# A change to a kernel

A Trainium2 kernel in Tile. Each change is traced through the code before it is run; then its result is given, and at the end why.

## The kernel

This version passes the check below. Parts that the changes do not touch are left out, as marked.

~~~python
from collections import deque
from contextlib import ExitStack
import concourse.bass as bass
import concourse.tile as tile
from concourse import mybir
from concourse.masks import make_identity
from concourse._compat import with_exitstack
F32 = mybir.dt.float32
AF = mybir.ActivationFunctionType
ALU = mybir.AluOpType
AX = mybir.AxisListType
PSUM = bass.MemoryType.PSUM
@with_exitstack
def kernel_body(
    ctx: ExitStack,
# ... lines 16 to 24 left out
    ba: bass.AP,
# ... lines 26 to 30 left out
    c0: bass.AP,
    c1: bass.AP,
    c2: bass.AP,
    c3: bass.AP,
    f0: bass.AP,
    f1: bass.AP,
    f2: bass.AP,
    out: bass.AP,
):
    nc = tc.nc
    B, C, H, W = x.shape
    N = H * W
    CR = w1t.shape[1]
    F = 512
    NB = N // F
    NC = NB // 2
    R = C // 3
    STEPS = 16
    IMG = NB * STEPS
    LEAD = STEPS + 6
# ... lines 51 to 59 stand in the diff
    dens = ctx.enter_context(tc.tile_pool(name="dens", bufs=1))
    ps_sc = ctx.enter_context(tc.tile_pool(name="ps_sc", bufs=1, space=PSUM))
    ps_mx = ctx.enter_context(tc.tile_pool(name="ps_mx", bufs=1, space=PSUM))
    ps_acc = ctx.enter_context(tc.tile_pool(name="ps_acc", bufs=1, space=PSUM))
    ps_m = ctx.enter_context(tc.tile_pool(name="ps_m", bufs=1, space=PSUM))
    ctx.enter_context(tc.manual_schedule())
    def load(t, b, c):
        for s in range(2):
# ... lines 68 to 74 stand in the diff
        load(t, b, c)
        xi[what, b, c] = t
    def leave(b, c, what):
        free["xi"] += 1
        xi.pop((what, b, c))
    visit(0, 0, "st")
    visit(0, 1, "st")
    ident = const.tile([128, 128], F32, name="ident")
    make_identity(nc, ident)
    gavg = const.tile([128, 128], F32, name="gavg")
    gq = gavg.rearrange("p (s a b) -> p s a b", s=2, b=2)
    idq = ident.rearrange("p (s a b) -> p s a b", s=2, b=2)
    gs = const.tile([128, R // 2], F32, name="gs")
    nc.vector.tensor_tensor(gs, idq[:, 0, :, 0], idq[:, 0, :, 1], ALU.add)
    nc.vector.tensor_tensor(gs, gs, idq[:, 1, :, 0], ALU.add)
    nc.vector.tensor_tensor(gs, gs, idq[:, 1, :, 1], ALU.add)
    nc.vector.tensor_scalar(gs, gs, 0.25, None, ALU.mult)
    for s in range(2):
        for i in range(2):
            nc.vector.tensor_copy(gq[:, s, :, i], gs)
    slope = const.tile([128, 3], F32, name="slope")
    for i, a in enumerate((a1, a2, aa)):
        nc.scalar.dma_start(out=slope[:, i : i + 1], in_=a.partition_broadcast(128))
    nslope = const.tile([128, 3], F32, name="nslope")
    nc.vector.tensor_scalar(nslope, slope, -1.0, None, ALU.mult)
    w1r = const.tile([128, 3, 128], F32, name="w1r")
    w2r = const.tile([128, 3, 128], F32, name="w2r")
    wa_sb = const.tile([128, 3, C], F32, name="wa_sb")
    bq = const.tile([128, 2], F32, name="bq")
    bk = const.tile([128, 2], F32, name="bk")
    ba_row = const.tile([128, C], F32, name="ba_row")
    one_row = const.tile([128, 128], F32, name="one_row")
    for t in (w1r, w2r, bq, ba_row, one_row):
        nc.vector.memset(t, 0.0)
    nc.vector.memset(one_row[0:1], 1.0)
    nc.vector.memset(one_row[R : R + 1], 1.0)
    nc.vector.tensor_reduce(out=bk[:, 0:1], in_=ident[:, CR::32], axis=AX.X, op=ALU.add)
    for k in range(4):
        nc.scalar.dma_start(out=bq[32 * k : 32 * k + CR, 0:1], in_=b1.unsqueeze(1))
        nc.scalar.dma_start(out=bk[32 * k : 32 * k + CR, 0:1], in_=b2.unsqueeze(1))
    for t in (bq, bk):
        nc.vector.tensor_scalar(t[:, 1:2], t[:, 0:1], -1.0, None, ALU.mult)
    st = dens.tile([128, 6 * CR + 4 * C], F32, tag="z", name="stage")
    s1 = st[:, 0 : 3 * CR].rearrange("p (g o) -> p g o", g=3)
    s2 = st[:, 3 * CR : 6 * CR].rearrange("p (g o) -> p g o", g=3)
    sa = st[:, 6 * CR : 6 * CR + 3 * C].rearrange("p (g o) -> p g o", g=3)
    sb = st[:, 6 * CR + 3 * C :]
    for s in range(2):
        p = slice(R * s, R * s + R)
# ... lines 124 to 126 left out
        nc.scalar.dma_start(out=sb[R * s : R * s + 1], in_=ba.unsqueeze(0))
    for k in range(4):
        at = slice(32 * k, 32 * k + CR)
        nc.vector.tensor_copy(w1r[:, :, at], s1)
        p = slice(R * (k % 2), R * (k % 2) + R)
        nc.vector.tensor_copy(w2r[p, :, at], s2[p])
    for g in range(3):
        nc.vector.tensor_copy(
            wa_sb[:, g, :].rearrange("p (h r) -> p h r", h=3),
            sa[:, g, :].rearrange("p (r h) -> p h r", h=3),
        )
    for s in range(2):
        p = slice(R * s, R * s + 1)
        nc.vector.tensor_copy(
            ba_row[p].rearrange("p (h r) -> p h r", h=3),
            sb[p].rearrange("p (r h) -> p h r", h=3),
        )
    negmax = const.tile([128, 4, 128], F32, name="negmax")
    nc.gpsimd.memset(negmax, 0.0)
    mm = const.tile([128, 3, 24], F32, name="mm")
    cb = const.tile([128, 3, 10], F32, name="cb")
    ff = const.tile([128, 3, 9], F32, name="ff")
    for src, dst, at, n in (
        (m0, mm, 0, 3), (m1, mm, 3, 9), (m2, mm, 12, 9), (m3, mm, 21, 3),
        (c0, cb, 0, 3), (c1, cb, 3, 3), (c2, cb, 6, 3), (c3, cb, 9, 1),
        (f0, ff, 0, 3), (f1, ff, 3, 3), (f2, ff, 6, 3),
    ):
        for s in range(2):
            nc.scalar.dma_start(
                out=dst[R * s : R * s + R, :, at : at + n],
                in_=src.rearrange("(r g) i j -> r g (i j)", g=3),
            )
    wsp = const.tile([128, 3, 24], F32, name="wsp")
    tf = const.tile([128, 3, 9], F32, name="tf")
    la = const.tile([128, 3, 3], F32, name="la")
    lb = const.tile([128, 3, 3], F32, name="lb")
    lc = const.tile([128, 3, 9], F32, name="lc")
    sp = dens.tile([128, 6, 3, 24], F32, tag="s", name="sp")
    e = sp[:, 0]
    nc.vector.scalar_tensor_tensor(e, mm, -1.0, mm, ALU.mult, ALU.max)
    nc.scalar.activation(e, e, AF.Exp, scale=-1.0)
    d = sp[:, 1]
    nc.vector.tensor_scalar(d, e, 2.0, None, ALU.add)
    nc.vector.reciprocal(d, d)
    s = sp[:, 2]
    nc.vector.tensor_tensor(s, e, d, ALU.mult)
    z = sp[:, 3]
    nc.vector.tensor_tensor(z, s, s, ALU.mult)
    p = sp[:, 4]
    nc.vector.tensor_scalar(p, z, 1.0 / 15.0, None, ALU.mult)
    for k in (13.0, 11.0, 9.0, 7.0, 5.0, 3.0):
        nc.vector.scalar_tensor_tensor(p, p, 1.0 / k, z, ALU.add, ALU.mult)
    nc.vector.scalar_tensor_tensor(p, p, 1.0, s, ALU.add, ALU.mult)
    nc.vector.tensor_scalar(d, mm, 0.0, None, ALU.max)
    nc.vector.scalar_tensor_tensor(wsp, p, 2.0, d, ALU.mult, ALU.add)
    nc.scalar.activation(tf, ff, AF.Tanh)
    q = sp[:, 5, :, 0:3]
    nc.vector.tensor_copy(lb, cb[:, :, 3:6])
    for j in range(3):
        w1j = wsp[:, :, 3 + j : 12 : 3]
        nc.vector.tensor_tensor(
            lc[:, :, j::3], w1j, tf[:, :, j : j + 1].to_broadcast([128, 3, 3]), ALU.mult
        )
        nc.vector.tensor_tensor(
            q, w1j, cb[:, :, j : j + 1].to_broadcast([128, 3, 3]), ALU.mult
        )
        nc.vector.tensor_tensor(lb, lb, q, ALU.add)
        dst = q if j else la
        nc.vector.tensor_tensor(
            dst, w1j, wsp[:, :, j : j + 1].to_broadcast([128, 3, 3]), ALU.mult
# ... lines 197 to 208 stand in the diff
    late = []
    def job(parts, first=False):
        (jobs.appendleft if first else jobs.append)(parts)
    def request(kind, fn):
        loads.append((kind, fn))
    def run_due(t):
        todo = due.get(t, [])
        i = 0
# ... lines 217 to 223 stand in the diff
        now[0] = t
        run_due(t)
        while jobs and guest[0] <= t:
            parts = jobs.popleft()
            guest[0] = t + parts[-1][0]
            for k, fn, cost in parts:
                at(t + k, fn, cost)
            run_due(t)
        held = set()
        for kind, fn in list(loads):
            if free[kind] > 0 and kind not in held:
                loads.remove((kind, fn))
# ... lines 236 to 249 stand in the diff
    norms = {}
    def norm_stat(key, k, src):
        if key not in stats:
            stats[key] = small.tile(
                [128, 24, 6], F32, tag="st", bufs=3, name=f"st_{key[0]}_{key[1]}"
            )
        nc.vector.bn_stats(stats[key][:, k, :], src)
    def norm_end(key, n, t, then=None):
        nm = f"{key[0]}_{key[1]}"
        cell = {}
        def first():
            mv = cell["mv"] = small.tile([128, 2], F32, tag="mv", name=f"mv_{nm}")
            nc.vector.bn_aggr(mv, stats.pop(key)[:, 0:n, :])
            pm = cell["pm"] = ps_m.tile([128, 2, F], F32, tag="m", name=f"pm_{nm}")
            nc.tensor.matmul(pm[:, 0, 0:2], lhsT=gavg, rhs=mv, start=True, stop=True)
        def second():
            mv, pm = cell["mv"], cell["pm"]
            res = cell["res"] = small.tile([128, 2], F32, tag="nrm", bufs=4, name=f"nrm_{nm}")
            nc.vector.tensor_copy(res, pm[:, 0, 0:2])
            dv = small.tile([128, 2], F32, tag="dv", name=f"dv_{nm}")
            nc.vector.tensor_tensor(dv[:, 0:1], mv[:, 0:1], res[:, 0:1], ALU.subtract)
            nc.vector.tensor_tensor(dv[:, 0:1], dv[:, 0:1], dv[:, 0:1], ALU.mult)
            nc.vector.tensor_copy(dv[:, 1:2], dv[:, 0:1])
            nc.tensor.matmul(pm[:, 1, 0:2], lhsT=gavg, rhs=dv, start=True, stop=True)
        def third():
            res, pm = cell["res"], cell["pm"]
            ve = cell["ve"] = small.tile([128, 1], F32, tag="ve", name=f"ve_{nm}")
            nc.vector.tensor_tensor(ve, res[:, 1:2], pm[:, 1, 0:1], ALU.add)
            nc.vector.tensor_scalar(ve, ve, 1e-5, None, ALU.add)
            sq = cell["sq"] = small.tile([128, 1], F32, tag="sq", name=f"sq_{nm}")
            nc.scalar.activation(sq, ve, AF.Sqrt)
            at(now[0] + 1, fourth, 1.0)
        def fourth():
            res, ve, sq = cell["res"], cell["ve"], cell["sq"]
            rq = small.tile([128, 1], F32, tag="rq", name=f"rq_{nm}")
            nc.vector.reciprocal(rq, sq)
            nc.vector.tensor_tensor(rq, rq, ve, ALU.mult)
            nc.vector.tensor_tensor(rq, rq, sq, ALU.add)
            nc.vector.tensor_scalar(rq, rq, 0.5, None, ALU.mult)
# ... lines 289 to 308 stand in the diff
    def prelu(dst, src, nm, bias, nslope):
        n = 1
        for k in src.shape[1:]:
            n *= k
        parts = []
        for i in range(2):
            u = work.tile([128, 768], F32, tag=f"pr{i}", name=f"pr{i}_{nm}")
            parts.append(u)
        for u, sign, k in zip(parts, (1.0, -1.0), (0, 1)):
            u = u[bias[1], 0:n] if bias else u[:, 0:n]
            if len(src.shape) == 3:
                u = u.rearrange("p (a n) -> p a n", a=src.shape[1])
            if bias:
                nc.scalar.activation(
                    u, src, AF.Relu, bias=bias[0][bias[1], k : k + 1], scale=sign
                )
            else:
                nc.scalar.activation(u, src, AF.Relu, scale=sign)
        def last():
            for i, d in enumerate(dst):
                m = n // len(dst)
                a, c_ = (
                    u[bias[1] if bias else slice(0, 128), m * i : m * i + m] for u in parts
                )
                if len(d.shape) == 3:
                    a, c_ = (u.rearrange("p (a n) -> p a n", a=d.shape[1]) for u in (a, c_))
                nc.vector.scalar_tensor_tensor(d, c_, nslope, a, ALU.mult, ALU.add)
        return last
    def keys(b, c, what, done=None):
        t = xi[what, b, c]
        cell = {}
        def begin():
            if b not in kt:
                kt[b] = kpool.tile([128, N // 4], F32, tag="k", name=f"k_{b}")
# ... lines 343 to 354 stand in the diff
        job([(0, begin, 0.0), (1, lambda: cell["last"](), 0.7)])
    def queries(b, c, what, done=None):
        t = xi[what, b, c]
# ... lines 358 to 370 stand in the diff
            if done:
# ... lines 372 to 378 stand in the diff
            (0, begin, 0.0), (1, lambda: cell[0](), 0.7), (1, lambda: half(1), 0.0),
            (2, lambda: cell[1](), 0.7),
        ])
    def values(b, c, i, what, done=None):
        t = xi[what, b, c]
        cell = {}
        def begin():
            if (b, c) not in vt:
                v = vt[b, c] = vpool.tile([128, 2, 4, C + 1], F32, tag="v", name=f"v_{b}_{c}")
                nc.gpsimd.memset(v[:, :, :, C : C + 1], 1.0)
            v = vt[b, c]
            pv = ps_m.tile([128, 2, F], F32, tag="m", name=f"pv_{b}_{c}_{i}")
            for j in range(2):
                k = 2 * i + j
                for g in range(4):
                    for s in range(2):
                        p = slice(R * s, R * s + R)
# ... lines 396 to 402 stand in the diff
                [v[:, s, 2 * i : 2 * i + 2, 0:C] for s in range(2)],
                pv[:, :, 0 : 2 * C], f"v_{b}_{c}_{i}", None, nslope[:, 2:3],
            )
            if done:
                done()
        job([(0, begin, 0.0), (1, lambda: cell["last"](), 1.1)])
    rowmax = {}
    def tile_of(q, n, j):
        a = (n % 2) * 256 + (j % 2) * 128
        return q[:, j // 2, a : a + 128]
    def max_step(m):
        b, n, i = m // IMG, m % IMG // STEPS, m % STEPS
        if b >= B:
            return
        if i == 0:
            rowmax[b, n] = small.tile([128, 4, 4], F32, tag="rm", bufs=3, name=f"rm_{b}_{n}")
        j, k = divmod(i, 4)
        sc = ps_mx.tile([128, 2, F], F32, tag="mx", name=f"mx_{b}_{n}_{i}")
        for s in range(2):
            g = 2 * (k % 2) + s
            r = slice(32 * g, 32 * g + CR)
            u = (k // 2) * F
            nc.tensor.matmul(
                sc[:, s, :], lhsT=tile_of(qt[b, n // 2], n, j)[r], rhs=kt[b][r, u : u + F],
# ... lines 427 to 433 left out
    def max_end(b, n):
        rm = small.tile([128, 4], F32, tag="rn", name=f"rn_{b}_{n}")
        nm = negmax
        cell = {}
        def collect():
            nc.vector.tensor_reduce(
                out=rm, in_=rowmax.pop((b, n)), axis=AX.X, op=ALU.max, negate=True
            )
            nc.vector.tensor_copy(nm[:, :, CR::32], rm.unsqueeze(2).to_broadcast([128, 4, 4]))
        def turn():
            pt = cell["pt"] = ps_m.tile([128, 2, F], F32, tag="m", name=f"pt_{b}_{n}")
            for t in range(4):
                nc.tensor.transpose(pt[:, 0, t * 128 : (t + 1) * 128], nm[:, t, :], ident)
        def add():
            u = (n % 2) * 256
            q = qt[b, n // 2][:, :, u : u + 256]
            nc.vector.tensor_tensor(
                q, q, cell["pt"][:, 0, :].rearrange("p (s t) -> p s t", s=2), ALU.add
            )
        def begin():
            collect()
            job([(0, turn, 0.0), (1, add, 0.7)], first=True)
        at(now[0], begin, 0.4)
    ex = {}
    acc = {}
    xc = {}
# ... lines 460 to 466 stand in the diff
            r = slice(32 * g, 32 * g + CR + 1)
            k = (p // 2) * 128
            nc.tensor.matmul(
                sc[:, s, :], lhsT=kt[b][r, k : k + 128], rhs=qt[b, n // 2][r, :, u : u + 256],
                start=True, stop=True,
            )
        return lambda: nc.scalar.activation(e, sc, AF.Exp)
    def attend(t):
        b, n, p = t // IMG, t % IMG // STEPS, t % STEPS
        if p == 0:
            acc[b, n] = ps_acc.tile([128, 4, 256], F32, tag="acc", name=f"acc_{b}_{n}")
        a, e = acc[b, n], ex.pop(t)
        v = vt[b, 2 * (p // 8) + p % 2]
        for s in range(2):
            for j in range(4):
                nc.tensor.matmul(
                    a[:, j, 0 : C + 1], lhsT=e[:, s, j * 128 : j * 128 + 128],
                    rhs=v[:, s, p // 2 % 4, :],
                    start=p == 0 and s == 0 and j % 2 == 0, stop=p == STEPS - 1 and s == 1,
# ... lines 486 to 489 left out
    def finish(b, n, t):
        a = acc.pop((b, n))
        rc = small.tile([128, 4], F32, tag="rc", name=f"rc_{b}_{n}")
        o = work.tile([128, 2, 3, 2, R], F32, tag="o", name=f"o_{b}_{n}")
        cell = {}
        def evacuate():
            nc.vector.reciprocal(rc, a[:, :, C])
            for j in range(4):
                dst = o[:, j % 2, :, j // 2, :]
                src = a[:, j, 0:C].rearrange("p (g r) -> p g r", g=3)
                if j % 2:
                    nc.vector.tensor_scalar(dst, src, rc[:, j : j + 1], None, ALU.mult)
                else:
                    nc.scalar.activation(dst, src, AF.Copy, scale=rc[:, j : j + 1])
        def turn():
            po = cell["po"] = ps_m.tile([128, 4, 256], F32, tag="m", name=f"po_{b}_{n}")
            for k in range(2):
                for g in range(3):
                    nc.tensor.transpose(
# ... lines 509 to 648 stand in the diff
            for g in range(3):
                at(now[0] + 3 + 2 * g, lambda g=g: stat(g), 0.7)
        def stat(g):
            norm_stat((b, 0), 3 * c + g, xi["st", b, c][:, g, :])
            if g == 2:
                leave(b, c, "st")
                then()
        at(t, lambda: request("xi", begin))
    def use(b, c, what, t, k, q, v):
        left = [k + q + 2 * v]
        def done():
            left[0] -= 1
            if not left[0]:
# ... lines 662 to 669 stand in the diff
            if q:
                queries(b, c, what, done)
            if v:
                for i in range(2):
                    values(b, c, i, what, done)
        at(t, lambda: request("xi", begin))
    def prepare(b, t):
        seen = []
# ... lines 678 to 684 stand in the diff
        for c in range(NC):
            look(b, c, t + 4 + 12 * c, then)
        for c in (2, 3):
            use(b, c, "v", t + 112 + 6 * (c - 2), 0, 0, 1)
# ... lines 689 to 701 stand in the diff
        for g in range(3):
            norm_stat((0, 0), 3 * c + g, xi["st", 0, c][:, g, :])
        leave(0, c, "st")
    def settle():
# ... lines 706 to 712 stand in the diff
        settle()
    for m in range(LEAD):
        max_step(m)
        settle()
# ... lines 717 to 723 stand in the diff
        b = t // IMG
        if t % IMG == 0:
            within(b, t)
            if b + 1 < B:
                prepare(b + 1, t)
        now[0] = t
        run = scores(t + 1) if t + 1 < last else None
        max_step(t + LEAD)
        if run:
            run()
# ... lines 734 to 740 stand in the diff
    import numpy as _np
    import concourse.bacc as _bacc
    import concourse.tile as _tile
    from concourse import mybir as _mybir
    from concourse.bass_utils import run_bass_kernel_spmd as _run
    given = [
        ("x", inputs["x"]),
        ("w1t", inputs["L0_conv_w1"].T),
        ("b1", inputs["L0_conv_b1"]),
        ("a1", inputs["L0_conv_a1"]),
        ("w2t", inputs["L0_conv_w2"].T),
        ("b2", inputs["L0_conv_b2"]),
        ("a2", inputs["L0_conv_a2"]),
        ("wat", inputs["L0_conv_wa"].T),
        ("ba", inputs["L0_conv_ba"]),
        ("aa", inputs["L0_conv_aa"]),
    ]
    for name in ("m0", "m1", "m2", "m3", "b0", "b1", "b2", "b3", "f0", "f1", "f2"):
        given.append((f"den_{name}", inputs[f"L1_conv_{name}"]))
    nc = _bacc.Bacc("TRN2", target_bir_lowering=False, num_devices=1)
    arrays, args = {}, []
    for name, a in given:
        a = _np.ascontiguousarray(a)
        arrays[f"in_{name}_dram"] = a
        args.append(nc.dram_tensor(f"in_{name}_dram", a.shape, _mybir.dt.from_np(a.dtype), kind="ExternalInput").ap())
    shape, dtype = (inputs["x"].shape, "float32")
    dt = _mybir.dt.from_np(_np.dtype(dtype))
    args.append(nc.dram_tensor("out_0_dram", shape, dt, kind="ExternalOutput").ap())
# ... lines 769 to 772 left out
~~~

## The check

Each version is built for the chip and then run in the instruction-level simulator with its race detector on. The run must end, and the outputs must be finite and agree with the reference within bounds. A version can fail by a data race, a semaphore race, a deadlock, NaN or inf, wrong values, a read of memory that it has not written, or a refusal by the build. The simulator fills memory that was never written with NaN and refuses most reads of bytes that still belong to an earlier tile. Tile gives a tile its slot at its first write; tiles of one tag take their slots in the order in which the code first writes them, while other ready work may be reordered; a deadlock over slots is found when the kernel is built.

## Change 1, to the kernel above

~~~diff
--- before.py
+++ after.py
@@ -51,9 +51,10 @@
     xv = x.rearrange("b (r g) y z -> b r g (y z)", g=3)
     ov = out.rearrange("b (r g) y z -> b r g (y z)", g=3)
     const = ctx.enter_context(tc.tile_pool(name="const", bufs=1))
-    xpool = ctx.enter_context(tc.tile_pool(name="xpool", bufs=NC + 1))
+    xpool = ctx.enter_context(tc.tile_pool(name="xpool", bufs=3))
     xin = ctx.enter_context(tc.tile_pool(name="xin", bufs=2))
     vpool = ctx.enter_context(tc.tile_pool(name="vpool", bufs=NC + 2))
+    fold = ctx.enter_context(tc.tile_pool(name="fold", bufs=1))
     kpool = ctx.enter_context(tc.tile_pool(name="kpool", bufs=2))
     work = ctx.enter_context(tc.tile_pool(name="work", bufs=1))
     small = ctx.enter_context(tc.tile_pool(name="small", bufs=2))
@@ -68,7 +69,7 @@
             at = s * N // 2 + c * F
             nc.sync.dma_start(out=t[R * s : R * s + R], in_=xv[b, :, :, at : at + F])
     xi = {}
-    free = {"xi": 2, "xc": NC + 1, "z": 1}
+    free = {"xi": 2, "xc": 3, "z": 1}
     def visit(b, c, what):
         free["xi"] -= 1
         t = xin.tile([128, 3, F], F32, tag="xi", name=f"xi_{what}_{b}_{c}")
@@ -197,12 +198,21 @@
         )
         if j:
             nc.vector.tensor_tensor(la, la, q, ALU.add)
+    wx = const.tile([128, 3, 2, 3], F32, name="wx")
+    bx = const.tile([128, 2, 3, 2, 3], F32, name="bx")
+    nc.vector.tensor_copy(wx[:, :, 0, :], wsp[:, :, 0:3])
+    nc.vector.tensor_copy(wx[:, :, 1, :], la)
+    for i, k in enumerate((-0.5, 0.5)):
+        nc.vector.scalar_tensor_tensor(
+            bx[:, i, :, 0, :], wsp[:, :, 0:3], k, cb[:, :, 0:3], ALU.mult, ALU.add
+        )
+        nc.vector.scalar_tensor_tensor(bx[:, i, :, 1, :], la, k, lb, ALU.mult, ALU.add)
     due = {}
     now = [0]
     def at(t, fn, cost=0.0):
         due.setdefault(max(t, now[0]), []).append((fn, cost))
-    backlog = deque()
-    credit = [0.0]
+    credit = {"DVE": 0.0, "ACT": 0.0}
+    units = deque()
     jobs = deque()
     guest = [0]
     loads = deque()
@@ -217,7 +227,7 @@
         while i < len(todo):
             fn, cost = todo[i]
             fn()
-            credit[0] -= cost
+            credit["DVE"] -= cost
             i += 1
         due.pop(t, None)
     def work_off(t, rate):
@@ -236,14 +246,7 @@
                 fn()
             else:
                 held.add(kind)
-        credit[0] = min(credit[0] + rate, 2 * rate)
-        while backlog and credit[0] > 0:
-            fn, cost, kind = backlog[0]
-            if kind and not free[kind]:
-                break
-            backlog.popleft()
-            fn()
-            credit[0] -= cost
+        density_step(t, rate)
         while late:
             late.pop(0)()
     stats = {}
@@ -289,20 +292,66 @@
             nc.vector.reciprocal(res[:, 1:2], rq)
             norms[key] = res
             if key[1] == 1:
-                sh = small.tile([128, 2], F32, tag="sh", name=f"sh_{nm}")
+                nmr = small.tile([128, 1], F32, tag="nmr", name=f"nmr_{nm}")
                 nc.vector.scalar_tensor_tensor(
-                    sh[:, 0:1], rq, 0.5, res[:, 0:1], ALU.mult, ALU.add
-                )
-                nc.vector.scalar_tensor_tensor(
-                    sh[:, 1:2], rq, -0.5, res[:, 0:1], ALU.mult, ALU.add
-                )
-                norms[key] = res, sh
+                    nmr, res[:, 0:1], -1.0, res[:, 1:2], ALU.mult, ALU.mult
+                )
+                wn = small.tile([128, 3, 2, 3], F32, tag="wn", name=f"wn_{nm}")
+                nc.vector.tensor_scalar(wn, wx, res[:, 1:2], None, ALU.mult)
+                bn = small.tile([128, 2, 3, 2, 3], F32, tag="bn", name=f"bn_{nm}")
+                for i in range(2):
+                    nc.vector.scalar_tensor_tensor(
+                        bn[:, i].rearrange("p a b c -> p (a b c)"),
+                        wx.rearrange("p a b c -> p (a b c)"), nmr,
+                        bx[:, i].rearrange("p a b c -> p (a b c)"), ALU.mult, ALU.add,
+                    )
+                norms[key] = wn, bn
             if then:
                 then()
         at(t, lambda: job([(0, first, 0.4), (1, second, 0.8), (2, third, 0.4)]))
-    def normalise(b, c, what):
-        t, res = xi[what, b, c], norms[b, 0]
-        nc.gpsimd.tensor_scalar(t, t, res[:, 0:1], res[:, 1:2], ALU.subtract, ALU.mult)
+    wf = {}
+    def weights(b, then):
+        res = norms[b, 0]
+        cell = {}
+        def scale():
+            for k, src, n in (("q", w1r, 2), ("k", w2r, 1), ("v", wa_sb, 1)):
+                d = wf[k, b] = fold.tile(
+                    [128, 3, src.shape[2]], F32, tag=f"w{k}", bufs=n, name=f"w{k}_{b}"
+                )
+                nc.scalar.activation(d, src, AF.Copy, scale=res[:, 1:2])
+            mb = cell["mb"] = fold.tile([128, 128], F32, tag="mb", name=f"mb_{b}")
+            nc.vector.tensor_copy(mb, res[:, 0:1].to_broadcast([128, 128]))
+        def products():
+            pf = cell["pf"] = ps_m.tile([128, 2, F], F32, tag="m", name=f"pf_{b}")
+            p = slice(0, R)
+            for g in range(3):
+                nc.tensor.matmul(
+                    pf[:, 0, 0:2], lhsT=wf["q", b][p, g, :], rhs=res[p, 0:2],
+                    start=g == 0, stop=g == 2,
+                )
+            for g in range(3):
+                nc.tensor.matmul(
+                    pf[:, 0, 2:4], lhsT=wf["k", b][:, g, :], rhs=res[:, 0:2],
+                    start=g == 0, stop=g == 2,
+                )
+            for g in range(3):
+                nc.tensor.matmul(
+                    pf[:, 1, 0:C], lhsT=cell["mb"][p], rhs=wf["v", b][p, g, :],
+                    start=g == 0, stop=g == 2,
+                )
+        def offsets():
+            pf = cell["pf"]
+            for k, src, at_, n in (("bq", bq, 0, 2), ("bk", bk, 2, 1)):
+                d = wf[k, b] = fold.tile([128, 2], F32, tag=k, bufs=n, name=f"{k}_{b}")
+                nc.vector.tensor_tensor(
+                    d[:, 0:1], src[:, 0:1], pf[:, 0, at_ : at_ + 1], ALU.subtract
+                )
+                nc.vector.tensor_scalar(d[:, 1:2], d[:, 0:1], -1.0, None, ALU.mult)
+            d = wf["ba", b] = fold.tile([128, C], F32, tag="ba", name=f"ba_{b}")
+            nc.vector.tensor_tensor(d, ba_row, pf[:, 1, 0:C], ALU.subtract)
+            then()
+        at(now[0], scale, 0.3)
+        at(now[0] + 1, lambda: job([(0, products, 0.0), (1, offsets, 1.0)]))
     kt = {}
     vt = {}
     qt = {}
@@ -343,12 +392,12 @@
             pk = ps_m.tile([128, 2, F], F32, tag="m", name=f"pk_{b}_{c}")
             for g in range(3):
                 nc.tensor.matmul(
-                    pk[:, 0, :], lhsT=w2r[:, g, :], rhs=t[:, g, :], start=g == 0, stop=g == 2
+                    pk[:, 0, :], lhsT=wf["k", b][:, g, :], rhs=t[:, g, :], start=g == 0, stop=g == 2
                 )
             p = slice(64 * (c % 2), 64 * (c % 2) + 64)
             u = (c // 2) * F
             cell["last"] = prelu(
-                [kt[b][p, u : u + F]], pk[p, 0, :], f"k_{b}_{c}", (bk, p), nslope[p, 1:2]
+                [kt[b][p, u : u + F]], pk[p, 0, :], f"k_{b}_{c}", (wf["bk", b], p), nslope[p, 1:2]
             )
             if done:
                 done()
@@ -358,13 +407,13 @@
         every = slice(0, 128)
         cell = {}
         def begin():
-            q = qt[b, c] = work.tile([128, 2, F], F32, tag="q", bufs=3, name=f"q_{b}_{c}")
+            q = qt[b, c] = work.tile([128, 2, F], F32, tag="q", bufs=2, name=f"q_{b}_{c}")
             pq = cell["pq"] = ps_m.tile([128, 2, F], F32, tag="m", name=f"pq_{b}_{c}")
             for g in range(3):
                 for s in range(2):
                     p = slice(R * s, R * s + R)
                     nc.tensor.matmul(
-                        pq[:, s, :], lhsT=w1r[p, g, :], rhs=t[p, g, :],
+                        pq[:, s, :], lhsT=wf["q", b][p, g, :], rhs=t[p, g, :],
                         start=g == 0, stop=g == 2,
                     )
             half(0)
@@ -372,7 +421,7 @@
                 done()
         def half(s):
             cell[s] = prelu(
-                [qt[b, c][:, s, :]], cell["pq"][:, s, :], f"q_{b}_{c}_{s}", (bq, every),
+                [qt[b, c][:, s, :]], cell["pq"][:, s, :], f"q_{b}_{c}_{s}", (wf["bq", b], every),
                 nslope[:, 0:1],
             )
         job([
@@ -396,7 +445,7 @@
                         nc.tensor.matmul(
                             pv[:, s, j * C : j * C + C],
                             lhsT=t[p, g, k * 128 : k * 128 + 128] if g < 3 else one_row[p],
-                            rhs=wa_sb[p, g, :] if g < 3 else ba_row[p],
+                            rhs=wf["v", b][p, g, :] if g < 3 else wf["ba", b][p],
                             start=g == 0, stop=g == 3,
                         )
             cell["last"] = prelu(
@@ -460,7 +509,7 @@
     def scores(t):
         b, n, p = t // IMG, t % IMG // STEPS, t % STEPS
         sc = ps_sc.tile([128, 2, F], F32, tag="sc", name=f"sc_{b}_{n}_{p}")
-        e = ex[t] = work.tile([128, 2, F], F32, tag="e", bufs=3, name=f"e_{b}_{n}_{p}")
+        e = ex[t] = work.tile([128, 2, F], F32, tag="e", bufs=2, name=f"e_{b}_{n}_{p}")
         u = (n % 2) * 256
         for s in range(2):
             g = 2 * (p % 2) + s
@@ -509,140 +558,201 @@
                         po[:, g, k * 128 : k * 128 + 128],
                         o[:, k, g].rearrange("p s r -> p (s r)"), ident,
                     )
-        u = slice((n % 2) * 256, (n % 2) * 256 + 256)
+        u = slice((n % 4) * 256, (n % 4) * 256 + 256)
         def residual():
-            xcc = xc[b, n // 2]
+            xcc = xc[b, n // 4]
             nc.vector.tensor_tensor(xcc[:, :, u], xcc[:, :, u], cell["po"][:, 0:3, :], ALU.add)
             at(now[0] + 1, stat, 1.3)
         def stat():
             for g in range(3):
-                norm_stat((b, 1), 3 * n + g, xc[b, n // 2][:, g, u])
+                norm_stat((b, 1), 3 * n + g, xc[b, n // 4][:, g, u])
             if n == NB - 1:
                 norm_end((b, 1), 3 * NB, now[0] + 1, lambda: density(b))
         def begin():
-            if (b, n // 2) in xc:
+            if (b, n // 4) in xc:
                 job([(0, turn, 0.0), (1, residual, 1.0)])
             else:
                 at(now[0] + 1, begin)
         late.append(evacuate)
         at(t + 1, begin, 1.0)
-    STT = 1.215
+    ACT_RATE = 2.6
+    COST = {"DVE": 1.22, "ACT": 1.23, "TANH": 1.05}
+    pools = {"l": [], "t": []}
+    for kind, n in (("l", 8), ("t", 6)):
+        for i in range(n):
+            buf = dens.tile([128, 2 * F], F32, tag=f"{kind}{i}", name=f"d{kind}{i}")
+            pools[kind].append(buf)
+    zs = {}
+    class Unit:
+        def __init__(self, b, c, g, s):
+            self.key = b, c, g, s
+            self.at = {}
+            self.buf = {}
+            self.todo = {"DVE": deque(), "ACT": deque()}
+            self.left = {"l": 6, "t": 9}
+            self.held = {"l": 0, "t": 0}
+            add = self.add
+            for i in range(3):
+                add("ACT", ("t", 0, i), [], self.tanh0, makes="t")
+                add("ACT", ("l", 1, i), [], self.linear, makes="l")
+            for i in range(3):
+                for j in range(3):
+                    add(
+                        "DVE", ("mix", i, j), [("t", 0, j), ("l", 1, i)], self.mix,
+                        frees=("t", 0, j) if i == 2 else None,
+                    )
+                add("ACT", ("t", 1, i), [("mix", i, 2)], self.tanh, makes="t")
+            for i in range(3):
+                add("DVE", ("gate", 1, i), [("t", 1, i)], self.gate, frees=("t", 1, i))
+            for i in range(3):
+                add("ACT", ("l", 2, i), [("gate", 1, 0)], self.scaled, makes="l")
+                for j in (1, 2):
+                    add("DVE", ("add", 2, i, j), [("gate", 1, j), ("l", 2, i)], self.more)
+                add("ACT", ("t", 2, i), [("add", 2, i, 2)], self.tanh, makes="t")
+            for i in range(3):
+                add("DVE", ("gate", 2, i), [("t", 2, i)], self.gate, frees=("t", 2, i))
+            add("ACT", ("l", 3, 0), [("gate", 2, 0)], self.scaled, makes="z")
+            for j in (1, 2):
+                add("DVE", ("add", 3, 0, j), [("gate", 2, j), ("l", 3, 0)], self.more)
+        def add(self, eng, name, after, fn, makes=None, frees=None):
+            self.todo[eng].append((name, after, fn, makes, frees))
+        def name(self, k):
+            return "_".join(str(i) for i in (*k, *self.key))
+        def take(self, k, kind):
+            if kind == "z":
+                b, c, g, s = self.key
+                if s == 0:
+                    free["z"] -= 1
+                    zs[b, c, g] = dens.tile([128, 2, 2 * F], F32, tag="z", name=f"z_{b}_{c}_{g}")
+                self.buf[k] = zs[b, c, g][:, s, :]
+            else:
+                self.left[kind] -= 1
+                self.held[kind] += 1
+                self.buf[k] = pools[kind].pop(0)
+        def give(self, k):
+            self.held[k[0]] -= 1
+            pools[k[0]].append(self.buf[k])
+        def src(self):
+            b, c, g, s = self.key
+            return xc[b, c][:, g, :]
+        def tanh0(self, k):
+            b, c, g, s = self.key
+            wn, bn = norms[b, 1]
+            i = k[2]
+            nc.scalar.activation(
+                self.buf[k], self.src(), AF.Tanh, bias=bn[:, s, g, 0, i : i + 1],
+                scale=wn[:, g, 0, i : i + 1],
+            )
+        def linear(self, k):
+            b, c, g, s = self.key
+            wn, bn = norms[b, 1]
+            i = k[2]
+            nc.scalar.activation(
+                self.buf[k], self.src(), AF.Identity, bias=bn[:, s, g, 1, i : i + 1],
+                scale=wn[:, g, 1, i : i + 1],
+            )
+        def tanh(self, k):
+            nc.scalar.activation(self.buf[k], self.buf["l", k[1], k[2]], AF.Tanh)
+        def scaled(self, k):
+            g = self.key[2]
+            n, i = k[1], k[2]
+            w = 3 + 9 * (n - 1) + 3 * i
+            nc.scalar.activation(
+                self.buf[k], self.buf["l", n - 1, 0], AF.Identity,
+                bias=cb[:, g, 3 * n + i : 3 * n + i + 1], scale=wsp[:, g, w : w + 1],
+            )
+        def stt(self, dst, src, factor):
+            nc.vector.scalar_tensor_tensor(dst, src, factor, dst, ALU.mult, ALU.add)
+        def mix(self, k):
+            g, i, j = self.key[2], k[1], k[2]
+            self.stt(self.buf["l", 1, i], self.buf["t", 0, j], lc[:, g, 3 * i + j : 3 * i + j + 1])
+        def gate(self, k):
+            g, n, i = self.key[2], k[1], k[2]
+            f = 3 * n + i
+            self.stt(self.buf["l", n, i], self.buf["t", n, i], tf[:, g, f : f + 1])
+        def more(self, k):
+            g, n, i, j = self.key[2], *k[1:]
+            w = 3 + 9 * (n - 1) + 3 * i + j
+            self.stt(self.buf["l", n, i], self.buf["l", n - 1, j], wsp[:, g, w : w + 1])
+            if (n, i, j) == (2, 2, 2):
+                for q in range(3):
+                    self.give(("l", 1, q))
+            if (n, j) == (3, 2):
+                for q in range(3):
+                    self.give(("l", 2, q))
+                b, c, g, s = self.key
+                if s == 1:
+                    ending(b, c, g)
+        def may(self, kind, older):
+            if kind == "z":
+                return free["z"] > 0 or self.key[3] == 1
+            spare = len(pools[kind])
+            for u in older:
+                spare -= min(u.left[kind], {"l": 6, "t": max(0, 3 - u.held["t"])}[kind])
+            return spare > 0
+        def step(self, eng, t, older):
+            todo = self.todo[eng]
+            while todo and credit[eng] > 0:
+                name, after, fn, makes, frees = todo[0]
+                if any(self.at.get(a, t) >= t for a in after if eng == "ACT" or a[0] in "lt"):
+                    return
+                if makes and not self.may(makes, older):
+                    return
+                todo.popleft()
+                if makes:
+                    self.take(name, makes)
+                fn(name)
+                self.at[name] = t
+                if frees:
+                    self.give(frees)
+                credit[eng] -= COST["TANH" if name[0] == "t" and name[1] else eng]
+    def density_step(t, rate):
+        credit["DVE"] = min(credit["DVE"] + rate, 2 * rate)
+        credit["ACT"] = min(credit["ACT"] + ACT_RATE, 2 * ACT_RATE)
+        for eng in ("ACT", "DVE"):
+            for n in range(min(3, len(units))):
+                units[n].step(eng, t, list(units)[:n])
+        while units and not units[0].todo["DVE"]:
+            units.popleft()
     def density(b):
-        chunk = {}
-        def unit(c, g):
-            nm = f"{b}_{c}_{g}"
-            cell = {}
-            def shift():
-                res, sh = norms[b, 1]
-                xs = cell["x"] = dens.tile([128, 2, F], F32, tag="xs", bufs=2, name=f"xs_{nm}")
-                for i in range(2):
-                    nc.gpsimd.tensor_scalar(
-                        xs[:, i, :], xc[b, c][:, g, :], sh[:, i : i + 1], res[:, 1:2],
-                        ALU.subtract, ALU.mult,
-                    )
-            def tanh(k, i):
-                t = dens.tile([128, 2, F], F32, tag="th", bufs=6, name=f"t{k}_{nm}_{i}")
-                if k == 0:
-                    nc.scalar.activation(
-                        t, cell["x"], AF.Tanh, bias=cb[:, g, i : i + 1], scale=wsp[:, g, i : i + 1]
-                    )
-                else:
-                    nc.scalar.activation(t, cell[k, i], AF.Tanh)
-                cell["t", k, i] = t
-            def linear(i):
-                l = dens.tile([128, 2, F], F32, tag="lg", bufs=6, name=f"l1_{nm}_{i}")
-                nc.scalar.activation(
-                    l, cell["x"], AF.Identity, bias=lb[:, g, i : i + 1], scale=la[:, g, i : i + 1]
-                )
-                cell[1, i] = l
-            def scaled(k, i):
-                if k == 3:
-                    if g == 0:
-                        free["z"] -= 1
-                        chunk["z"] = dens.tile([128, 3, 2, F], F32, tag="z", name=f"z_{b}_{c}")
-                    l = chunk["z"][:, g]
-                else:
-                    l = dens.tile([128, 2, F], F32, tag="lg", bufs=6, name=f"l{k}_{nm}_{i}")
-                w = 3 + 9 * (k - 1) + 3 * i
-                nc.scalar.activation(
-                    l, cell[k - 1, 0], AF.Identity,
-                    bias=cb[:, g, 3 * k + i : 3 * k + i + 1], scale=wsp[:, g, w : w + 1],
-                )
-                cell[k, i] = l
-            def mixed(i, j):
-                nc.vector.scalar_tensor_tensor(
-                    cell[1, i], cell["t", 0, j], lc[:, g, 3 * i + j : 3 * i + j + 1], cell[1, i],
-                    ALU.mult, ALU.add,
-                )
-            def added(k, i, j):
-                w = 3 + 9 * (k - 1) + 3 * i + j
-                nc.vector.scalar_tensor_tensor(
-                    cell[k, i], cell[k - 1, j], wsp[:, g, w : w + 1], cell[k, i],
-                    ALU.mult, ALU.add,
-                )
-            def gated(k, i):
-                f = 3 * k + i
-                nc.vector.scalar_tensor_tensor(
-                    cell[k, i], cell["t", k, i], tf[:, g, f : f + 1], cell[k, i],
-                    ALU.mult, ALU.add,
-                )
-            def act(fn, *a):
-                return (lambda: fn(*a)), 0.0, "z" if fn is scaled and a == (3, 0) and g == 0 else None
-            def dve(fn, *a):
-                return (lambda: fn(*a)), STT, None
-            opening = [[act(tanh, 0, i), act(linear, i)] for i in range(3)]
-            def body(nxt):
-                ahead = nxt["opening"] if nxt else [[], [], []]
-                todo = [act(nxt["shift"])] if nxt else []
-                for i in range(3):
-                    todo += [dve(mixed, i, j) for j in range(3)] + [act(tanh, 1, i)]
-                for i in range(3):
-                    todo += [dve(gated, 1, i), act(scaled, 2, i)]
-                for i in range(3):
-                    todo += [dve(added, 2, i, 1), dve(added, 2, i, 2), act(tanh, 2, i)]
-                    if i == 1:
-                        todo += ahead[0]
-                todo += [dve(gated, 2, 0), act(scaled, 3, 0), *ahead[1]]
-                todo += [dve(gated, 2, 1), dve(gated, 2, 2), *ahead[2]]
-                todo += [dve(added, 3, 0, 1), dve(added, 3, 0, 2)]
-                return todo
-            return {"shift": shift, "opening": opening, "body": body}
-        def ending(c):
-            t = now[0]
-            z = chunk["z"]
-            s = dens.tile([128, 3, F], F32, tag="s", name=f"s_{b}_{c}")
-            def total():
-                nc.gpsimd.tensor_tensor(s, z[:, :, 0, :], z[:, :, 1, :], ALU.add)
-            def signs():
-                nc.scalar.activation(s, s, AF.Sign, scale=-1.0)
-                for i in range(2):
-                    nc.gpsimd.tensor_tensor(z[:, :, i, :], z[:, :, i, :], s, ALU.mult)
-            def sigmoids():
-                nc.scalar.activation(z, z, AF.Sigmoid)
-                nc.gpsimd.tensor_tensor(s, z[:, :, 1, :], z[:, :, 0, :], ALU.subtract)
-                free["z"] += 1
-            def size():
-                nc.scalar.activation(s, s, AF.Abs)
-            def store():
-                xcc = xc.pop((b, c))
+        for c in range(2):
+            for g in range(3):
+                for s in range(2):
+                    units.append(Unit(b, c, g, s))
+    def ending(b, c, g):
+        t = now[0]
+        z = zs.pop((b, c, g))
+        nm = f"{b}_{c}_{g}"
+        s = dens.tile([128, 2 * F], F32, tag="s", name=f"s_{nm}")
+        def total():
+            nc.gpsimd.tensor_tensor(s, z[:, 0, :], z[:, 1, :], ALU.add)
+        def signs():
+            nc.scalar.activation(s, s, AF.Sign, scale=-1.0)
+            nc.gpsimd.tensor_tensor(
+                z, z, s.unsqueeze(1).to_broadcast([128, 2, 2 * F]), ALU.mult
+            )
+        def sigmoids():
+            nc.scalar.activation(z, z, AF.Sigmoid)
+            nc.gpsimd.tensor_tensor(s, z[:, 1, :], z[:, 0, :], ALU.subtract)
+            free["z"] += 1
+        def size():
+            nc.scalar.activation(s, s, AF.Abs)
+        def store():
+            x_ = xc[b, c][:, g, :]
+            nc.vector.scalar_tensor_tensor(x_, s, 1e-6, x_, ALU.max, ALU.add)
+            for i in range(2):
+                k = i * N // 2 + c * 2 * F
+                nc.sync.dma_start(
+                    out=ov[b, :, g, k : k + 2 * F], in_=x_[R * i : R * i + R]
+                )
+            if g == 2:
+                xc.pop((b, c))
                 free["xc"] += 1
-                nc.vector.scalar_tensor_tensor(xcc, s, 1e-6, xcc, ALU.max, ALU.add)
-                for i in range(2):
-                    k = i * N // 2 + c * F
-                    nc.sync.dma_start(out=ov[b, :, :, k : k + F], in_=xcc[R * i : R * i + R])
-            at(t + 1, total)
-            at(t + 3, signs)
-            at(t + 7, sigmoids)
-            at(t + 10, size)
-            at(t + 11, store, 1.75)
-        units = [unit(c, g) for c in range(NC) for g in range(3)]
-        units[0]["shift"]()
-        for part in units[0]["opening"]:
-            backlog.extend(part)
-        for k, u in enumerate(units):
-            backlog.extend(u["body"](units[k + 1] if k + 1 < len(units) else None))
-            if k % 3 == 2:
-                backlog.append((lambda c=k // 3: ending(c), 0.0, None))
+        at(t + 1, total)
+        at(t + 2, signs)
+        at(t + 4, sigmoids)
+        at(t + 6, size)
+        at(t + 7, store, 1.3)
     def look(b, c, t, then):
         def begin():
             visit(b, c, "st")
@@ -662,8 +772,7 @@
                 leave(b, c, what)
         def begin():
             visit(b, c, what)
-            at(now[0] + 3, lambda: normalise(b, c, what))
-            at(now[0] + 8, work)
+            at(now[0] + 4, work)
         def work():
             if k:
                 keys(b, c, what, done)
@@ -678,7 +787,7 @@
         def then():
             seen.append(0)
             if len(seen) == NC:
-                norm_end((b, 0), 3 * NC, now[0] + 1, normed)
+                norm_end((b, 0), 3 * NC, now[0] + 1, lambda: weights(b, normed))
         def normed():
             for c in range(NC):
                 use(b, c, "kv", max(now[0], t + 56 + 12 * c), 1, c == 0, c < 2)
@@ -689,13 +798,14 @@
     def within(b, t):
         for c in range(1, NC):
             use(b, c, "q", t + 32 * (c - 1), 0, 1, 0)
-        for c in range(NC):
+        for c in range(2):
             def fetch(c=c):
                 free["xc"] -= 1
-                t = xpool.tile([128, 3, F], F32, tag="xc", name=f"xc_{b}_{c}")
-                load(t, b, c)
-                xc[b, c] = t
-            at(t + 32 * c + 9, lambda fetch=fetch: request("xc", fetch))
+                t = xpool.tile([128, 3, 2, F], F32, tag="xc", name=f"xc_{b}_{c}")
+                for i in range(2):
+                    load(t[:, :, i, :], b, 2 * c + i)
+                xc[b, c] = t.rearrange("p g a n -> p g (a n)")
+            at(t + 64 * c + 6, lambda fetch=fetch: request("xc", fetch))
     for c in range(NC):
         if c >= 2:
             visit(0, c, "st")
@@ -706,7 +816,7 @@
         while jobs or any(k <= now[0] + 8 for k in due):
             work_off(now[0], 0.0)
             now[0] += 1
-    norm_end((0, 0), 3 * NC, 0)
+    norm_end((0, 0), 3 * NC, 0, lambda: weights(0, lambda: None))
     settle()
     for c in range(NC):
         use(0, c, "kv", now[0], 1, c == 0, 1)
@@ -717,7 +827,7 @@
     assert not due and not loads
     now[0] = 0
     guest[0] = 0
-    RATE = 4.4
+    RATE = 4.5
     last = B * IMG
     scores(0)()
     for t in range(last):
@@ -734,7 +844,7 @@
         attend(t)
         work_off(t, RATE - 1.215)
     t = last
-    while due or backlog or jobs or loads:
+    while due or units or jobs or loads:
         work_off(t, RATE)
         t += 1
 def kernel(**inputs):
~~~

### Trace

1. Diff in order.
 - `xpool` goes from NC+1 slots to 3 slots of a doubled tile `[128, 3, 2, F]`; new `fold` pool; `free["xc"]` = 3.
 - New const `wx`, `bx`; `credit` is split by engine; `backlog` becomes `units`; `density_step` is called.
 - `norm_end` for key 1 makes `nmr`, `wn`, `bn`; `normalise` is removed, `weights` is added (tags wq, wk, wv, mb, bq, bk, ba; PSUM tag m).
 - keys, queries and values read `wf`.
 - Tag `q` goes from 3 to 2 slots, tag `e` from 3 to 2.
 - `finish` indexes by `n // 4`; density is rewritten around `Unit` with hand-held buffers l0..l7 and t0..t5.
 - `use` works 4 steps after the load instead of 8; `prepare` goes through `weights`; `within` fetches two double chunks; `RATE` is 4.5.

2. Shapes. `gq` splits 128 as s=2, a, b=2 and `gs` is R//2 wide, so R=64 and C=192. `kt` is `N // 4` wide, and a row block holds 8 of the 128-key groups over the 16 steps and two s, which gives N=4096, NB=8, NC=4, IMG=128, LEAD=22.

3. Is the fold of the norm right? Normalised x is (x − mean)·rstd per partition, and `gavg` makes `res` equal on p and p+64. `wf` is weight·rstd. `products` forms the sum of wf·mean: over 64 partitions for q, and over 128 for k, where `w2r` is zero in the other half. `bk` keeps its 1 at row CR because `w2r` is zero in that column. `wf["ba"]` is nonzero on rows where `ba_row` was 0, but `one_row` is zero there. The values agree.

4. PSUM in `products`: the q group ends before the k group's start clears the bits of the same bank. The Trainium skill's PSUM page says a first matmul clears bits, not data, so columns 0:2 survive. `pf[:, 1]` is another bank. DVE reads wait on Tile's dependencies.

5. Density biases: the old input was (x − mean ∓ 0.5/rstd)·rstd. The new bias is w·(−mean·rstd) + w·(∓0.5) + cb, with `bx` index 0 at −0.5, matching `sh[:, 0:1]`. `wn` scales by rstd. `la` and `lb` follow the same form, and both are complete when `bx` is made, after the j loop. This closes.

6. Space, since pools grew and two tags shrank. Bytes per partition with small tiles rounded up to 32: const 11456, xpool 3·12288=36864, xin 12288, vpool 6·6176=37056, fold 8288, kpool 8192, work 6144+8192+8192+3072=25600, small 3008, dens 8·4096+6·4096+8192+4096=69632. The sum is 212384. The SBUF page gives about 208 KiB, 212992. It fits by a few hundred bytes on printed tiles; a third `q` or `e` slot would not have fitted.

7. `e` with two slots: step t emits `scores(t + 1)` and its Exp, then `attend(t)`. e(t+1) takes the slot of e(t−1), which was read by `attend(t - 1)` one step earlier. Two are live at most, so this closes.

8. `q` with two slots: how many `q` tiles are live at once? A tile `qt[b, c]` is read by scores for n = 2c and 2c+1, steps 32c to 32c+31. Since step t emits `scores(t + 1)`, the last read comes at t = 32c+30. It is read first by `max_step(t + LEAD)` at t = 32c−22.

9. Creation times inside image b, t relative. `within` gives `use(b, c, "q", t + 32 * (c - 1), 0, 1, 0)`: requests at 0, 32, 64, and work at +4, so q[b,1] is at about 5, q[b,2] at about 37, q[b,3] at about 69. Taken alone, q[b,c] arrives after the last read of q[b,c−2] at 32(c−1)−2, so two would suffice.

10. But `prepare(b + 1, t)` also runs. Its `normed` does `use(b, c, "kv", max(now[0], t + 56 + 12 * c), 1, c == 0, c < 2)`; for c=0 the q flag is true, so `queries(b + 1, 0)` runs. The looks begin at 4, 16, 28, 40; the last stat is near 47; norm and weights end near 54. The request is at 56, work at 60, the keys job at 60, the queries job at 61, with first q write at 62.

11. Allocation order by first write is therefore q[b,0], q[b,1], q[b,2], q[b+1,0], q[b,3]. q[b+1,0] at 62 takes the slot of q[b,1], whose last scores (t+1 = 63) were emitted earlier in step 62. That one closes narrowly.

12. q[b,3] is first written at about 70 by the prelu's `nc.vector.scalar_tensor_tensor`. The two slots hold q[b,2], read by scores through step 94, and q[b+1,0], which is read only from `max_step` at t = 128−22 = 106 and by scores from t = 127. Neither is released by t = 70. With three slots a third was free, namely that of q[b,0].

13. Does something else let it through? The DVE write of q[b,3] must wait for the PE scores of q[b,2] emitted up to step 94. In PE order, `max_step` at t = 74 (m = 96) comes first, and its matmul uses `tile_of(qt[b, 3], 6, j)`, so it waits on that DVE write. Later DVE work, such as the row maxima that release the single `mx` PSUM slot, also queues behind it. The body runs under `tc.manual_schedule()`, so the emitted order should hold. The cycle is: DVE write of q[b,3] → slot → later scores → PE queue → max matmul → that same write.

14. Could the request at 56 slip past 64 and change the picture? It would only swap q[b+1,0] and q[b,3]; then q[b+1,0] would need the slot of q[b,2] while that is still read until 94, and the DVE queue would stall the same way unless it slipped past 94. `max(now[0], ...)` with normed near 54 gives no such delay.

15. Condition: this needs `b + 1 < B`, B at least 2. x's shape is not printed, but the whole cross-image schedule is written for it.

16. Remaining places, briefly. wk, wv, bk, ba with one slot: values of image b end near its start, and `weights(b + 1)` comes near 51, so they close. wq and bq have two slots for the overlap in step 10. `xc` holds two tiles per image of three slots, gated by `free`. A unit makes 6 l, 9 t, as `left` says, and gives all back.

17. Weighing: arithmetic closes and space just fits, but the queue tag needs three live tiles and has two slots. The forecast is a slot cycle on tag `q`, found while the kernel is built. The lesser risk is the thin space margin, which would be a refusal instead.

Verdict before the run: it deadlocks (chance of passing: 9 in 100).

### Result

The version deadlocked.

~~~text
DeadlockException: Deadlock detected!
Tile v_1_2_3193 (needed by I-3194, InstMemset from kernel.py::437) is waiting for a slot of tag 'v' of pool 'vpool' (bufs=6); all of that tag's slots are held by v_0_0_355, v_0_1_415, v_0_2_475, v_0_3_535, v_1_0_2027, v_1_1_2327.
Tile pr0_q_0_3_1_2213 (needed by I-2215, InstActivation from kernel.py::371) is waiting for a slot of tag 'pr0' of pool 'work' (bufs=1); all of that tag's slots are held by pr0_q_0_3_0_2188.
Tile q_0_3_2180 (needed by I-2212, InstTensorScalarPtr from kernel.py::384) is waiting for a slot of tag 'q' of pool 'work' (bufs=2); all of that tag's slots are held by q_0_2_1424, q_1_0_1973.
Tile xi_kv_1_3_2722 (needed by I-2723, InstDMACopy from kernel.py::70) is waiting for a slot of tag 'xi' of pool 'xin' (bufs=2); all of that tag's slots are held by xi_kv_1_1_2192, xi_kv_1_2_2492.
Tile sc_0_4_8_2240 (needed by I-2242, InstMatmult from kernel.py::518) is waiting for a slot of tag 'sc' of pool 'ps_sc' (bufs=1); all of that tag's slots are held by sc_0_4_7_2217.
If the tiles on a line above must be live at the same time, raise bufs= for their tag or give some of them another tag.
  line 879, in kernel: with _tile.TileContext(nc) as tc:
~~~

## Trying a fix

Steps 11 and 12 found it: `q_0_3` waits while tag `q`, cut to `bufs=2`, is held by `q_0_2` and `q_1_0`. The `v`, `pr0`, `xi` and `sc` lines follow. A third slot exceeds step 6's space, so `q_1_0` must come later.

~~~diff
--- before.py
+++ after.py
@@ -791,5 +791,6 @@
         def normed():
             for c in range(NC):
-                use(b, c, "kv", max(now[0], t + 56 + 12 * c), 1, c == 0, c < 2)
+                use(b, c, "kv", max(now[0], t + 56 + 12 * c), 1, 0, c < 2)
+            use(b, 0, "q", max(now[0], t + 94), 0, 1, 0)
         for c in range(NC):
             look(b, c, t + 4 + 12 * c, then)
~~~

`q[b,3]`, near 69, now takes the slot of `q[b,1]`, last read at 62. `q[b+1,0]`, requested at 94 and written near 100, takes that of `q[b,2]`, last read at 94, before `max_step` needs it at 106. No space is added; one more `xi` visit fits between those at 92 and 112. Risks: job delay past 106, values work at 116 before `v[b,0]` ends at 118, or hidden density faults. Chance of passing: 71 in 100.

The patched version passed the check.

The run confirms that delaying the next image's first query ends the deadlock and that both slots suffice; the patched version was not run on a chip. It cures the fault: the writes themselves move, and two slots remain. It gives up the early query and its shared `kv` load, at the price of one more `xi` load. The values risk that the forecast named did not block the build. Both lines ran together, so neither is proven alone.

## Why change 1 failed

The rule comes from the message and the stated check: a tile takes its slot at its first write, and that slot stays taken until the last use of the tile in it. With fewer slots than live tiles, those prepared for the next image included, a first write waits for a last use. The build deadlocks where that last use itself waits, here through the order of the engines, on that write; a wait that closes no such cycle is safe. The starting kernel was protected by its third `q` slot.

On a chip. The build stops while the instructions are being ordered, so no program exists and nothing reaches a chip.

The trace in hindsight. The forecast before the run was right; steps 8 to 12 decided it by counting three live `q` tiles.

Step 13 gives a PE order that is true, but it is likely not the edge that closes first: "In PE order, `max_step` at t = 74 (m = 96) comes first". The program stops at I-2242, the scores for step 72, emitted in step 71. The Exp that would release `sc_0_4_7` likely sits behind I-2215 in ScalarE's order, and I-2215 waits for `pr0`.

Step 6 says "small 3008"; its printed tags sum to 3072, so the total is 212448.

Step 12's "namely that of q[b,0]" guesses which free slot would be taken.

The result shows a second image, settling step 15. The patched version keeps these pools and builds, so the space doubt in step 17 closes.

To carry over. When a change lowers `bufs=` for a tag, list every first write and last use of that tag, across the image boundary too, and count the tiles live at each write. Where they outnumber the slots, check whether the last use that the write waits for can run without that write.
